# A change to a kernel

A Trainium2 kernel in Tile. Each change is traced through the code before it is run; then its result is given, and at the end why.

## The kernel

This version passes the check below. Parts that the changes do not touch are left out, as marked.

~~~python
from collections import deque
from contextlib import ExitStack
import concourse.bass as bass
import concourse.tile as tile
from concourse import mybir
from concourse._compat import with_exitstack
from concourse.masks import make_identity
F32 = mybir.dt.float32
F32R = mybir.dt.float32r
BF16 = mybir.dt.bfloat16
I32 = mybir.dt.int32
AF = mybir.ActivationFunctionType
ALU = mybir.AluOpType
AX = mybir.AxisListType
PSUM = bass.MemoryType.PSUM
DRAM = bass.MemoryType.DRAM
P = 128
EPS = 1e-5
SLOPE = 0.01
BIG = 1e16
# ... lines 21 to 24 left out
class Background:
    def __init__(self):
        self.queue = deque()
    def add(self, gen):
        self.queue.append(gen)
    def step(self):
        while self.queue:
            try:
                next(self.queue[0])
                return
            except StopIteration:
                self.queue.popleft()
    def drain(self):
        while self.queue:
            self.step()
class Later:
# ... lines 41 to 43 left out
    def add(self, lag, fn, *args):
        self.due.append((self.now + lag, fn, args))
    def step(self):
        self.now += 1
        while self.due and self.due[0][0] <= self.now:
            _, fn, args = self.due.popleft()
            fn(*args)
    def flush(self):
        while self.due:
            _, fn, args = self.due.popleft()
            fn(*args)
# ... lines 55 to 69 left out
):
    nc = tc.nc
    N, DM = x.shape
    H, D = src_proj.shape[1:]
    HD = H * D
    NB = N // P
    KC = DM // P
    HC = HD // P
    W = 512
    RB = W // P
    NW = N // W
    GC = 8
    NG = NB // GC
    RPT = P // H
    assert DM == 512 and HD == 512 and D == 64 and N % 2048 == 0
    const = ctx.enter_context(tc.tile_pool(name="const", bufs=1))
    dram = ctx.enter_context(tc.tile_pool(name="dram", bufs=1, space=DRAM))
    ident = const.tile([P, P], F32, name="ident")
    make_identity(nc, ident)
    identb = const.tile([P, P], BF16, name="identb")
    nc.vector.tensor_copy(identb, ident)
# ... lines 91 to 96 left out
    for i in range(2):
        nc.gpsimd.memset(headb[i * D : (i + 1) * D, i * 16 : (i + 1) * 16], 1.0)
# ... lines 99 to 101 left out
    nc.gpsimd.memset(nbound, -BOUND1)
    d1_d = dram.tile([P, NB, HD], F32, name="d1_d")
    v0_d = dram.tile([HC, P, NB, 2 * D], F32, name="v0_d")
    s_d = dram.tile([NB, P, H], F32, name="s_d")
    t_d = dram.tile([NB * H, P], F32, name="t_d")
    r_d = dram.tile([NB * H, P], F32, name="r_d")
    den_d = dram.tile([2, 4, W], F32, name="den_d")
# ... lines 109 to 117 stand in the diff
    kn = stat.tile([P, NW], F32, name="kn")
    qn = stat.tile([P, NW], F32, name="qn")
    flags = stat.tile([P, 2], I32, name="flags")
    def normed(pool, xt, n):
        mv = pool.tile([P, n, 2], F32, name="mv")
        for j in range(n):
            stats = pool.tile([P, 6], F32, name="stats")
            nc.vector.bn_stats(stats, xt[:, j, :])
            nc.vector.bn_aggr(mv[:, j, :], stats)
        rstd = pool.tile([P, n], F32, name="rstd")
        nc.scalar.activation(rstd, mv[:, :, 1], AF.Sqrt, bias=eps)
        nc.vector.reciprocal(rstd, rstd)
        def block(j):
            t = pool.tile([P, DM], F32, name="hn", bufs=2)
            nc.vector.tensor_scalar(t, xt[:, j, :], mv[:, j, 0:1], rstd[:, j : j + 1], ALU.subtract, ALU.mult)
            return t
        return block
    def rows_of(ap, nb):
        return ap[bass.ts(nb, W), :].rearrange("(r p) d -> p r d", p=P)
    def load_amax(nb, pool):
        for r in range(RB):
            part = pool.tile([P, N // 1024], F32, name="mxp")
            for q in range(N // 1024):
                a = pool.tile([P, 1024], F32, name="mxa")
                nc.sync.dma_start(a, adj[bass.ts(nb * RB + r, P), bass.ts(q, 1024)])
# ... lines 143 to 184 stand in the diff
                    nc.tensor.transpose(tp[:, bass.ts(kc, P)], hn[:, bass.ts(kc, P)], ident)
                hT = pw.tile([P, DM], F32, name="hT")
                nc.scalar.activation(hT, tp, AF.Relu)
                mp = psm.tile([P, HD], F32, name="mp")
                for kc in range(KC):
                    nc.tensor.matmul(
                        mp, lhsT=hT[:, bass.ts(kc, P)], rhs=wt[:, kc, :],
# ... lines 192 to 209 stand in the diff
                d1.rearrange("p r (h d) -> p (r h) d", d=D),
                wexp[:, blk, :].rearrange("p r h -> p (r h)").unsqueeze(2).to_broadcast([P, RB * H, D]),
            )
            for c in range(HC):
                nc.sync.dma_start(v0_d[c][:, blk, :], vs[:, :, bass.ts(c, 2 * D)])
        bg.drain()
        ext = pc.tile([P, P], F32, name="ext")
        nc.gpsimd.memset(ext, 0.0)
        by_head = trg.rearrange("p rb h -> p h rb")
        nc.vector.tensor_reduce(ext[:, 0:H], by_head, AX.X, ALU.max)
        nc.vector.tensor_reduce(ext[:, H : 2 * H], by_head, AX.X, ALU.min)
        nc.vector.tensor_scalar_mul(ext[:, H : 2 * H], ext[:, H : 2 * H], -1.0)
        tp = pst.tile([P, 512], F32, tag="tp", name="etp")
        nc.tensor.transpose(tp[:, :P], ext, ident)
        ecol = pc.tile([P, 1], F32, name="ecol")
        nc.vector.tensor_reduce(ecol, tp[:, :P], AX.X, ALU.max)
        ediag = pc.tile([P, P], F32, name="ediag")
        nc.vector.tensor_scalar_mul(ediag, ident, ecol)
        tp = pst.tile([P, 512], F32, tag="tp", name="ebp")
        nc.tensor.matmul(tp[:, :P], lhsT=ones, rhs=ediag, start=True, stop=True)
        tb = pc.tile([P, 2 * H], F32, name="tb")
        nc.vector.tensor_copy(tb, tp[:, : 2 * H])
        spread = pc.tile([P, H], F32, name="spread")
# ... lines 233 to 240 left out
        tpairs = trg.rearrange("p (m k) h -> p m k h", k=2)
        td = pc.tile([P, NB // 2, H], F32, name="td")
        nc.vector.tensor_sub(td, tpairs[:, :, 0, :], tpairs[:, :, 1, :])
        nc.scalar.activation(wratio, td, AF.Exp, scale=SLOPE)
        tmax = tb[:, :H].unsqueeze(1).to_broadcast([P, NB, H])
        tn = pc.tile([P, NB, H], F32, name="tn")
        nc.vector.tensor_sub(tn, trg, tmax)
        nc.scalar.activation(gexp, tn, AF.Exp, scale=1.0 - SLOPE)
        un = pc.tile([P, NB, H], F32, name="un")
        nc.vector.tensor_add(un, src, tmax)
        nc.vector.tensor_scalar_max(un, un, 0.0)
        rexp = pc.tile([P, NB, H], F32, name="rexp")
        nc.scalar.activation(rexp, un, AF.Exp, scale=SLOPE - 1.0)
        for rows, dst in ((rexp, r_d), (trg, t_d)):
            flat = rows.rearrange("p rb h -> p (rb h)")
            for k in range(NB // RPT):
                tp = pst.tile([P, 512], F32, tag="tp", name="ttp")
                nc.tensor.transpose(tp[:, :P], flat[:, bass.ts(k, P)], ident)
                tt = pw.tile([P, P], F32, name="tt")
# ... lines 260 to 266 stand in the diff
        nc.vector.tensor_scalar(f, amax[:, blk], 1.0, None, ALU.is_le)
# ... lines 268 to 274 stand in the diff
        hns = normed(pw, x1t, RB)
        yield
        hT = ph.tile([P, KC, W], F32, name="hT1")
        for j in range(RB):
            tp = ptp.tile([P, 512], F32, tag="tp", name="h1tp")
            hn = hns(j)
            for kc in range(KC):
# ... lines 282 to 334 stand in the diff
                    np_[r : r + 32, :], lhsT=headb, rhs=sq[:, c, :], start=True, stop=True, tile_position=(0, r)
                )
# ... lines 337 to 347 stand in the diff
                    start=(kc == 0), stop=(kc == KC - 1),
                )
            vst = pw.tile([P, HD], F32, name="vst", bufs=2)
            nc.scalar.copy(vst, mp)
            nc.sync.dma_start(v1_d[:, g, :, c0 + j, :].rearrange("c p d -> p c d"), vst.rearrange("p (c d) -> p c d", c=HC))
            yield
    def reciprocals(pool, dsb, slot):
# ... lines 355 to 362 left out
        rb = pool.tile([P, W], F32, name="rb")
        for i in range(2):
            nc.sync.dma_start(rb[i * D : (i + 1) * D, :], rec[i].partition_broadcast(D))
        return rb
    def layer0():
        with ExitStack() as s:
            pat = s.enter_context(tc.tile_pool(name="f0a", bufs=NB + 2))
            psl = s.enter_context(tc.tile_pool(name="f0s", bufs=2))
            pmx = s.enter_context(tc.tile_pool(name="f0m", bufs=2))
            pv = s.enter_context(tc.tile_pool(name="f0v", bufs=3))
            pr = s.enter_context(tc.tile_pool(name="f0r", bufs=2))
            pp = s.enter_context(tc.tile_pool(name="f0p", bufs=9))
            pu = s.enter_context(tc.tile_pool(name="f0u", bufs=6))
            pe = s.enter_context(tc.tile_pool(name="f0e", bufs=1))
            px = s.enter_context(tc.tile_pool(name="f0x", bufs=2))
            pw = s.enter_context(tc.tile_pool(name="f0w", bufs=1))
# ... lines 379 to 391 stand in the diff
                for m in range(N // 512):
                    sl = psl.tile([P, RB, 512], F32, name="sl")
# ... lines 394 to 399 stand in the diff
                            nc.tensor.transpose(tp[:, bass.ts(r, P)], sl[:, r, bass.ts(j, P)], ident)
                        a = pat.tile([P, W], F32, name="a")
                        nc.scalar.copy(a, tp)
                        at[nb].append(a)
                        yield
            def finish(nb, c, osb, dsb, x1t):
                rec = reciprocals(pe, dsb, c % 2)
                yield
                yield
                nc.vector.tensor_mul(osb, osb, rec)
                yield
                tp = ptp.tile([P, 512], F32, tag="tp", name="otp")
                for r in range(RB):
                    nc.tensor.transpose(tp[:, bass.ts(r, P)], osb[:, bass.ts(r, P)], ident)
                cols = x1t[:, :, bass.ts(c, 2 * D)]
                nc.vector.tensor_add(cols, cols, tp.rearrange("p (r i) -> p r i", r=RB))
                yield
            def row_factors(nb, c):
                rbt = []
                for i in range(2):
                    t = pr.tile([P, W], F32, name="rbt")
                    nc.sync.dma_start(
                        t.rearrange("p (rb n) -> p rb n", n=P),
# ... lines 423 to 432 stand in the diff
                u = pu.tile([P, W], F32, name="u")
                nc.gpsimd.tensor_add(u, q, p1)
                dst.append(u)
            def sums(d, c, us, last):
                for (mm, i), u in us:
                    r = 64 * (mm // 2 % 2) + 32 * i
                    nc.tensor.matmul(
# ... lines 440 to 461 stand in the diff
                    for m in range(NB):
# ... lines 463 to 474 stand in the diff
                            nc.tensor.matmul(
                                o[i * D : (i + 1) * D, :], lhsT=vt[:, m % GC, i * D : (i + 1) * D], rhs=ps[i],
                                start=(m == 0), stop=(m == NB - 1),
                            )
                        if m % 2 == 0:
                            ps0 = ps
                        else:
# ... lines 482 to 506 stand in the diff
            pt = s.enter_context(tc.tile_pool(name="g0t", bufs=2))
            pp = s.enter_context(tc.tile_pool(name="g0p", bufs=2))
            psb = s.enter_context(tc.tile_pool(name="g0s", bufs=2))
            ptr = s.enter_context(tc.tile_pool(name="g0tr", bufs=2, space=PSUM))
            po = s.enter_context(tc.tile_pool(name="g0o", bufs=2, space=PSUM))
            v = pk.tile([P, NB, HD], F32, name="v")
            nc.sync.dma_start(v, d1_d)
            with tc.For_i(0, NB, 1) as rb:
                a = pa.tile([P, N], F32, name="a")
                nc.sync.dma_start(a, adj[bass.ds(rb * P, P), :])
                sc = psb.tile([P, 1, H], F32, name="sc")
                nc.sync.dma_start(sc, s_d[bass.ds(rb, 1), :, :].rearrange("r p h -> p r h"))
                xt = psb.tile([P, DM], F32, name="xt")
                nc.sync.dma_start(xt, x[bass.ds(rb * P, P), :])
                am = psb.tile([P, 1], F32, name="am")
                nc.vector.tensor_reduce(am, a, AX.X, ALU.max)
                nc.sync.dma_start(am_d[bass.ds(rb, 1), :].rearrange("r p -> p r"), am)
                for h in range(H):
                    nm2 = psb.tile([P, 2], F32, name="nm2")
                    sm2 = psb.tile([P, 2], F32, name="sm2")
                    t = pt.tile([P, N], F32, name="t")
                    nc.sync.dma_start(
                        t.rearrange("p (rb n) -> p rb n", n=P),
# ... lines 530 to 544 left out
                    o = po.tile([P, D], F32, name="go")
                    for q in range(N // 512):
                        tr = ptr.tile([P, 512], F32, name="tr")
                        for j in range(4):
                            nc.tensor.transpose(tr[:, bass.ts(j, P)], t[:, bass.ds(q * 512 + j * P, P)], ident)
                        pT = pp.tile([P, 512], F32, name="pT")
                        nc.scalar.copy(pT, tr)
                        for j in range(4):
                            mb = q * 4 + j
                            nc.tensor.matmul(
                                o, lhsT=pT[:, bass.ts(j, P)], rhs=v[:, mb, bass.ts(h, D)],
                                start=(mb == 0), stop=(mb == NB - 1),
                            )
                    den = psb.tile([P, 1], F32, name="gden")
                    nc.vector.tensor_reduce(den, sm2, AX.X, ALU.add)
                    nc.vector.reciprocal(den, den)
                    cols = xt[:, bass.ts(h, D)]
                    nc.vector.scalar_tensor_tensor(cols, o, den, cols, ALU.mult, ALU.add)
                nc.sync.dma_start(x1_d[bass.ds(rb * P, P), :], xt)
            nc.sync.dma_start(amax, am_d.rearrange("r p -> p r"))
        with ExitStack() as s:
            px = s.enter_context(tc.tile_pool(name="g0x", bufs=2))
# ... lines 567 to 578 stand in the diff
        layer0()
    with cmp0.Else():
        layer0_general()
    l0.close()
    with ExitStack() as s:
        pg = s.enter_context(tc.tile_pool(name="gd", bufs=1))
        pgp = s.enter_context(tc.tile_pool(name="gdp", bufs=1, space=PSUM))
        km = pg.tile([P, 1], F32, name="km")
        qm = pg.tile([P, 1], F32, name="qm")
        nc.vector.tensor_reduce(km, kn, AX.X, ALU.max)
        nc.vector.tensor_reduce(qm, qn, AX.X, ALU.max)
        nc.vector.tensor_mul(km, km, qm)
        ok = pg.tile([P, 1], F32, name="ok")
        nc.vector.tensor_scalar(ok, km, BOUND1 * BOUND1 * D, None, ALU.is_le)
        cnt = pgp.tile([P, 512], F32, name="cnt")
        nc.tensor.matmul(cnt[:, 0:1], lhsT=ones, rhs=ok, start=True, stop=True)
        nc.vector.tensor_scalar(ok, cnt[:, 0:1], P - 0.5, None, ALU.is_ge)
# ... lines 596 to 609 stand in the diff
            pd = s.enter_context(tc.tile_pool(name="f1dn", bufs=1, space=PSUM))
            ptp = s.enter_context(tc.tile_pool(name="f1tp", bufs=2, space=PSUM))
            wot = pc.tile([P, HC, DM], F32, name="wot")
            nc.sync.dma_start(wot, wo.rearrange("h d o -> (h d) o").rearrange("(c p) o -> p c o", p=P))
            top = pc.tile([P, NB], F32, name="top")
            nc.vector.tensor_scalar(top, amax, 1.0, -1.0, ALU.max, ALU.add)
            nc.vector.tensor_scalar_mul(top, top, BIG)
            bg = Background()
# ... lines 618 to 645 stand in the diff
                yield
                nc.vector.tensor_mul(att[:, c, :], osb, rec)
                yield
            def output(nb, att):
                for j in range(RB):
                    xt = pe.tile([P, DM], F32, name="xo")
                    nc.sync.dma_start(xt, x1_d[bass.ts(nb * RB + j, P), :])
                    tp = ptp.tile([P, 512], F32, tag="tp", name="wtp1")
                    for c in range(HC):
                        nc.tensor.matmul(
                            tp, lhsT=att[:, c, bass.ts(j, P)], rhs=wot[:, c, :], start=(c == 0), stop=(c == HC - 1)
                        )
                    nc.vector.tensor_add(xt, xt, tp)
                    nc.sync.dma_start(out[bass.ts(nb * RB + j, P), :], xt)
                    yield
            dm = [[] for _ in range(NW + 1)]
            NP = NB // 2
            state = {}
# ... lines 664 to 674 stand in the diff
                kt, vt = state["kv"]
                qt = state["q"]
                es = []
                for i in range(2):
                    sc = psc.tile([P, 2, W], F32, name="sc1")
# ... lines 680 to 686 stand in the diff
                    nc.vector.tensor_add(e, sc, dm[nb][cp // 2][:, 2 * (cp % 2) : 2 * (cp % 2) + 2, :])
                    nc.scalar.activation(e, e, AF.Exp, bias=nbound)
                    u = pu.tile([P, W], F32, name="u")
                    nc.gpsimd.tensor_add(u, e[:, 0, :], e[:, 1, :])
                    es.append((e, u))
                return nb, c, cp, vt, es
# ... lines 693 to 695 left out
            def sums(d, four, cp):
                for r, u in four:
                    nc.tensor.matmul(
                        d[r : r + 32, :], lhsT=ones[:, :32], rhs=u,
                        start=(cp < 4), stop=(cp == NP - 1), tile_position=(0, r),
                    )
            def close(nb, c, o, d):
                if c == 0:
                    state["att"] = pa.tile([P, HC, W], F32, name="att")
                osb = pe.tile([P, W], F32, name="osb1")
                nc.scalar.copy(osb, o)
                dsb = pe.tile([P, W], F32, name="dsb1")
                nc.scalar.copy(dsb, d)
                bg.add(finish(nb, c, osb, dsb, state["att"]))
                if c == HC - 1:
                    bg.add(output(nb, state["att"]))
            def values(nb, c, cp, vt, es):
# ... lines 713 to 726 left out
                us.append([es[0][1], es[1][1]])
                if len(us) == 2:
                    late.add(1, join, us)
                    for i in range(2):
                        state["four"].append((64 * (cp // 2 % 2) + 32 * i, us[0][i]))
                    state["us"] = []
                if cp % 4 == 3:
                    late.add(2, sums, d, state["four"], cp)
                    state["four"] = []
                if cp == NP - 1:
                    late.add(2, close, nb, c, o, d)
            for _ in penalties(0):
                pass
            pending = None
            for nb in range(NW):
                nxt = penalties(nb + 1) if nb + 1 < NW else None
                for c in range(HC):
                    for cp in range(NP):
                        sc = scores(nb, c, cp)
                        if pending is not None:
                            values(*pending)
# ... lines 748 to 754 stand in the diff
                        pass
            values(*pending)
            late.flush()
            bg.drain()
    def layer1_general():
        CH = 1024
        NCH = N // CH
        with ExitStack() as s:
            kv = s.enter_context(tc.tile_pool(name="g1kv", bufs=1))
            kT = kv.tile([P, HC, N], F32, name="kT")
            vv = kv.tile([P, NB, HD], F32, name="vv")
            with ExitStack() as s2:
                pc = s2.enter_context(tc.tile_pool(name="g1c", bufs=1))
                pw = s2.enter_context(tc.tile_pool(name="g1w", bufs=1))
                pb = s2.enter_context(tc.tile_pool(name="g1b", bufs=1))
                pst = s2.enter_context(tc.tile_pool(name="g1t", bufs=2, space=PSUM))
                psm = s2.enter_context(tc.tile_pool(name="g1m", bufs=4, space=PSUM))
                ws = []
                for nm_, w in (("wk", wks), ("wq", wqs), ("wv", wvs)):
                    wt = pc.tile([P, KC, HD], F32, name=nm_)
                    for h in range(H):
                        nc.sync.dma_start(wt[:, :, bass.ts(h, D)], w[h].rearrange("(kc p) d -> p kc d", p=P))
                    ws.append(wt)
                wk, wq, wv = ws
                for nb in range(NW):
                    hT = pb.tile([P, KC, W], F32, name="ghT")
                    xt = pb.tile([P, RB, DM], F32, name="gxt")
                    nc.sync.dma_start(xt, rows_of(x1_d, nb))
                    hns = normed(pw, xt, RB)
                    for j in range(RB):
                        tp = pst.tile([P, KC, P], F32, name="gtp")
# ... lines 786 to 789 left out
                    for c in range(HC):
                        for w, kind in ((wk, 0), (wq, 1)):
                            mp = psm.tile([P, W], F32, tag="mp", name="gmp")
                            for kc in range(KC):
                                nc.tensor.matmul(
                                    mp, lhsT=w[:, kc, bass.ts(c, P)], rhs=hT[:, kc, :],
# ... lines 796 to 803 left out
                    for j in range(RB):
                        mp = psm.tile([P, W], F32, tag="mp", name="gmpv")
                        for kc in range(KC):
                            nc.tensor.matmul(
                                mp, lhsT=hT[:, kc, bass.ts(j, P)], rhs=wv[:, kc, :],
# ... lines 809 to 811 left out
            pk = s.enter_context(tc.tile_pool(name="g1k", bufs=1))
            psb = s.enter_context(tc.tile_pool(name="g1s", bufs=1))
            pp = s.enter_context(tc.tile_pool(name="g1p", bufs=2))
            psc = s.enter_context(tc.tile_pool(name="g1sc", bufs=2, space=PSUM))
            ptr = s.enter_context(tc.tile_pool(name="g1tr", bufs=2, space=PSUM))
            po = s.enter_context(tc.tile_pool(name="g1o", bufs=2, space=PSUM))
            wot = pk.tile([P, HC, DM], F32, name="gwot")
            nc.sync.dma_start(wot, wo.rearrange("h d o -> (h d) o").rearrange("(c p) o -> p c o", p=P))
            with tc.For_i(0, NB, 1) as rb:
                pen = pk.tile([P, N], F32, name="pen")
                nc.sync.dma_start(pen, adj[bass.ds(rb * P, P), :])
                blk = psb.tile([P, P], F32, name="eblk")
# ... lines 824 to 833 left out
                xt = psb.tile([P, DM], F32, name="gxo")
                nc.sync.dma_start(xt, x1_d[bass.ds(rb * P, P), :])
                att = psb.tile([P, HD], F32, name="gatt")
                for h in range(H):
# ... lines 838 to 841 left out
                    for c in range(NCH):
                        sc = psc.tile([P, CH], F32, name="gsc")
# ... lines 844 to 899 left out
def kernel(**inputs):
# ... lines 901 to 907 left out
    for name in _INS:
        a = _np.ascontiguousarray(inputs[name])
        arrays[f"in_{name}_dram"] = a
        args.append(nc.dram_tensor(f"in_{name}_dram", a.shape, _mybir.dt.from_np(a.dtype), kind="ExternalInput").ap())
    shape = tuple(inputs["x"].shape)
    args.append(nc.dram_tensor("out_0_dram", shape, F32, kind="ExternalOutput").ap())
# ... lines 914 to 917 left out
~~~

## The check

Each version is built for the chip and then run in the instruction-level simulator with its race detector on. The run must end, and the outputs must be finite and agree with the reference within bounds. A version can fail by a data race, a semaphore race, a deadlock, NaN or inf, wrong values, a read of memory that it has not written, or a refusal by the build. The simulator fills memory that was never written with NaN and refuses most reads of bytes that still belong to an earlier tile. Tile gives a tile its slot at its first write; tiles of one tag take their slots in the order in which the code first writes them, while other ready work may be reordered; a deadlock over slots is found when the kernel is built. The race detector takes semaphore waits and drains, with what follows from them, as order. Queue order serves between TensorE's matmuls and transposes, except in the row-tile case below; on another engine it does not order a compute instruction's write after an earlier compute instruction's read, whatever the distance. It also counts as data races, when nothing orders them, two engines on one PSUM bank and 32-partition quadrant, reads included; two matmuls from different row tiles of one tiling mode into one bank and quadrant; and two Pool instructions in which different Q7 cores both read or both write the same 16 partitions, the cores being counted from each operand's start partition. A wait on an engine's compute instruction covers its earlier compute instructions. Most reads of SBUF or PSUM bytes last written under another tensor's name are refused, padding included.

## Change 1, to the kernel above

~~~diff
--- before.py
+++ after.py
@@ -109,9 +109,10 @@
     rec_d = dram.tile([2, 2, W], F32, name="rec_d")
     am_d = dram.tile([NB, P], F32, name="am_d")
     x1_d = dram.tile([N, DM], F32, name="x1_d")
-    k_d = dram.tile([HC, NG, P, GC // 2, 2, 2 * P], F32, name="k_d")
+    k_d = dram.tile([HC, NG, P, 2, GC // 2, 2 * P], F32, name="k_d")
     v1_d = dram.tile([HC, NG, P, GC, 2 * D], F32, name="v1_d")
-    q_d = dram.tile([NW, HC, P, 2, 2, W], F32, name="q_d")
+    q_d = dram.tile([NW, HC, P, 2, W], F32, name="q_d")
+    w1_d = dram.tile([3, P, KC, HD], F32, name="w1_d")
     qg_d = dram.tile([P, HC, N], F32, name="qg_d")
     stat = ctx.enter_context(tc.tile_pool(name="stat", bufs=1))
     amax = stat.tile([P, NB], F32, name="amax")
@@ -143,42 +144,28 @@
                 nc.vector.tensor_reduce(part[:, q : q + 1], a, AX.X, ALU.max)
                 yield
             nc.vector.tensor_reduce(amax[:, nb * RB + r : nb * RB + r + 1], part, AX.X, ALU.max)
-    l0 = ExitStack()
-    keep = l0.enter_context(tc.tile_pool(name="l0keep", bufs=1))
-    wexp = keep.tile([P, NB, H], F32, name="wexp")
-    gexp = keep.tile([P, NB, H], F32, name="gexp")
-    wratio = keep.tile([P, NB // 2, H], F32, name="wratio")
-    with ExitStack() as s0:
-        pc = s0.enter_context(tc.tile_pool(name="p0c", bufs=1))
-        pw = s0.enter_context(tc.tile_pool(name="p0", bufs=3))
-        pb = s0.enter_context(tc.tile_pool(name="p0b", bufs=2))
-        pst = s0.enter_context(tc.tile_pool(name="p0t", bufs=3, space=PSUM))
-        psm = s0.enter_context(tc.tile_pool(name="p0m", bufs=3, space=PSUM))
+    def features(pc, pw, pb, pst, psm):
         wn = pc.tile([P, HC, DM], F32, name="wn")
         nc.sync.dma_start(wn, w0.rearrange("(c p) i -> p c i", p=P))
         bb = pc.tile([P, HD], F32, name="bb")
-        proj = pc.tile([P, 2, HD], F32, name="proj")
-        src = pc.tile([P, NB, H], F32, name="src")
-        trg = pc.tile([P, NB, H], F32, name="trg")
+        xts = {}
+        def load(nb):
+            xts[nb] = pb.tile([P, RB, DM], F32, name="xt")
+            nc.sync.dma_start(xts[nb], rows_of(x, nb))
+        load(0)
+        nc.sync.dma_start(bb, b0.partition_broadcast(P))
         wt = pc.tile([P, KC, HD], F32, name="wt")
         for kc in range(KC):
             tp = pst.tile([P, 512], F32, tag="tp", name="wtp")
             for c in range(HC):
                 nc.tensor.transpose(tp[:, bass.ts(c, P)], wn[:, c, bass.ts(kc, P)], ident)
             nc.scalar.copy(wt[:, kc, :], tp)
-        bg = Background()
-        bg.add(load_amax(0, pb))
         for nb in range(NW):
-            xt = pb.tile([P, RB, DM], F32, name="xt")
-            nc.sync.dma_start(xt, rows_of(x, nb))
-            if nb == 0:
-                nc.sync.dma_start(bb, b0.partition_broadcast(P))
-                nc.sync.dma_start(proj[:, 0, :], src_proj.rearrange("x h d -> (x h d)").partition_broadcast(P))
-                nc.sync.dma_start(proj[:, 1, :], trg_proj.rearrange("x h d -> (x h d)").partition_broadcast(P))
-            hns = normed(pw, xt, RB)
+            if nb + 1 < NW:
+                load(nb + 1)
+            hns = normed(pw, xts[nb], RB)
             d1 = pb.tile([P, RB, HD], F32, name="d1")
             for j in range(RB):
-                rb = nb * RB + j
                 tp = pst.tile([P, 512], F32, tag="tp", name="htp")
                 hn = hns(j)
                 for kc in range(KC):
@@ -192,18 +179,44 @@
                         start=(kc == 0), stop=(kc == KC - 1),
                     )
                 nc.vector.tensor_add(d1[:, j, :], mp, bb)
+            yield nb, d1
+    l0 = ExitStack()
+    keep = l0.enter_context(tc.tile_pool(name="l0keep", bufs=1))
+    wexp = keep.tile([P, NB, H], F32, name="wexp")
+    gexp = keep.tile([P, NB, H], F32, name="gexp")
+    wratio = keep.tile([P, NB // 2, H], F32, name="wratio")
+    with ExitStack() as s0:
+        pc = s0.enter_context(tc.tile_pool(name="p0c", bufs=1))
+        pw = s0.enter_context(tc.tile_pool(name="p0", bufs=3))
+        pb = s0.enter_context(tc.tile_pool(name="p0b", bufs=2))
+        pst = s0.enter_context(tc.tile_pool(name="p0t", bufs=3, space=PSUM))
+        psm = s0.enter_context(tc.tile_pool(name="p0m", bufs=3, space=PSUM))
+        for k, w in enumerate((wks, wqs, wvs)):
+            for kc in range(KC):
+                nc.scalar.dma_start(
+                    w1_d[k, :, kc, :].rearrange("p (h d) -> p h d", d=D),
+                    w[:, bass.ts(kc, P), :].rearrange("h p d -> p h d"),
+                )
+        src = pc.tile([P, NB, H], F32, name="src")
+        trg = pc.tile([P, NB, H], F32, name="trg")
+        proj = pc.tile([P, 2, HD], F32, name="proj")
+        bg = Background()
+        bg.add(load_amax(0, pb))
+        for nb, d1 in features(pc, pw, pb, pst, psm):
+            if nb == 0:
+                nc.sync.dma_start(proj[:, 0, :], src_proj.rearrange("x h d -> (x h d)").partition_broadcast(P))
+                nc.sync.dma_start(proj[:, 1, :], trg_proj.rearrange("x h d -> (x h d)").partition_broadcast(P))
+            blk = slice(nb * RB, (nb + 1) * RB)
+            for j in range(RB):
                 pr = pw.tile([P, 2, HD], F32, name="pr")
                 for s in range(2):
                     nc.gpsimd.tensor_mul(pr[:, s, :], d1[:, j, :], proj[:, s, :])
                 for s, dst in ((0, src), (1, trg)):
                     nc.vector.tensor_reduce(
-                        dst[:, rb, :], pr[:, s, :].rearrange("p (h d) -> p h d", d=D), AX.X, ALU.add
+                        dst[:, nb * RB + j, :], pr[:, s, :].rearrange("p (h d) -> p h d", d=D), AX.X, ALU.add
                     )
                 bg.step()
-                bg.step()
-            blk = slice(nb * RB, (nb + 1) * RB)
             nc.scalar.activation(wexp[:, blk, :], trg[:, blk, :], AF.Exp, scale=SLOPE)
-            nc.sync.dma_start(d1_d[:, blk, :], d1)
             vs = pb.tile([P, RB, HD], F32, name="vs")
             nc.vector.tensor_mul(
                 vs.rearrange("p r (h d) -> p (r h) d", d=D),
@@ -260,7 +273,7 @@
                 nc.vector.tensor_copy(tt, tp[:, :P])
                 nc.sync.dma_start(dst[bass.ts(k, P), :], tt)
         nc.sync.dma_start(s_d.rearrange("rb p h -> p rb h"), src)
-    def projections(nb, x1t, pw, pwt, ph, ptp, pmm):
+    def projections(nb, x1t, pw, pwt, ph, ptp):
         nc.sync.dma_start(rows_of(x1_d, nb), x1t)
         blk = slice(nb * RB, (nb + 1) * RB)
         f = pw.tile([P, RB], F32, name="f")
@@ -268,7 +281,7 @@
         fd = pw.tile([P, RB, P], BF16, name="fd")
         for r in range(RB):
             nc.vector.tensor_scalar_mul(fd[:, r, :], identb, f[:, r : r + 1])
-        mp = pmm.tile([P, W], F32, tag="mm", name="mpf")
+        mp = ptp.tile([P, 512], F32, tag="tp", name="mpf")
         nc.tensor.matmul(mp, lhsT=onesb, rhs=fd.rearrange("p r n -> p (r n)"), start=True, stop=True)
         fb = pw.tile([P, W], F32, name="fb")
         nc.scalar.copy(fb, mp)
@@ -282,53 +295,39 @@
                 nc.tensor.transpose(tp[:, bass.ts(kc, P)], hn[:, bass.ts(kc, P)], ident)
             nc.scalar.activation(hT[:, :, bass.ts(j, P)], tp.rearrange("p (k n) -> p k n", k=KC), AF.Relu)
             yield
-        def weights(w):
+        def weights(k):
             wt = pwt.tile([P, KC, HD], F32, name="w1")
-            for kc in range(KC):
-                nc.sync.dma_start(
-                    wt[:, kc, :].rearrange("p (h d) -> p h d", d=D),
-                    w[:, bass.ts(kc, P), :].rearrange("h p d -> p h d"),
-                )
+            nc.sync.dma_start(wt, w1_d[k])
             return wt
-        for kind, w in enumerate((wks, wqs)):
-            wt = weights(w)
+        for kind in range(2):
+            wt = weights(kind)
             sq = pw.tile([P, HC, W], BF16, name="sq")
             yield
             for c in range(HC):
-                mp = pmm.tile([P, W], F32, tag="mm", name="mpk")
+                mp = ptp.tile([P, 512], F32, tag="tp", name="mpk")
                 for kc in range(KC):
                     nc.tensor.matmul(
                         mp, lhsT=wt[:, kc, bass.ts(c, P)], rhs=hT[:, kc, :],
                         start=(kc == 0), stop=(kc == KC - 1),
                     )
                 nc.scalar.activation(sq[:, c, :], mp, AF.Square)
-                hi = pw.tile([P, W], F32R, name="hi")
-                lo = pw.tile([P, W], F32R, name="lo")
+                hl = pw.tile([P, 2, W], F32R, name="hl")
                 if kind == 0:
-                    nc.scalar.copy(hi, mp)
-                    nc.vector.tensor_sub(lo, mp, hi.bitcast(F32))
+                    nc.scalar.copy(hl[:, 0, :], mp)
+                    nc.vector.tensor_sub(hl[:, 1, :], mp, hl[:, 0, :].bitcast(F32))
+                    g, cp = (nb * RB) // GC, ((nb * RB) % GC) // 2
+                    nc.sync.dma_start(
+                        k_d[c, g, :, :, cp : cp + RB // 2, :],
+                        hl.bitcast(F32).rearrange("p t (k n) -> p t k n", n=2 * P),
+                    )
                 else:
                     qf = pw.tile([P, W], F32, name="qf")
                     nc.vector.scalar_tensor_tensor(qf, mp, 1.0 / D**0.5, fb, ALU.mult, ALU.mult)
-                    nc.scalar.copy(hi, qf)
-                    nc.vector.tensor_sub(lo, qf, hi.bitcast(F32))
-                for i in range(2):
-                    rows = slice(i * D, (i + 1) * D)
-                    for part, t in enumerate((hi, lo)):
-                        if kind == 0:
-                            g, cp = (nb * RB) // GC, ((nb * RB) % GC) // 2
-                            nc.sync.dma_start(
-                                k_d[c, g, part * D : (part + 1) * D, cp : cp + RB // 2, i, :],
-                                t[rows, :].bitcast(F32).rearrange("p (k n) -> p k n", n=2 * P),
-                            )
-                        else:
-                            for half in range(2):
-                                nc.sync.dma_start(
-                                    q_d[nb, c, half * D : (half + 1) * D, i, part, :],
-                                    t[rows, :].bitcast(F32),
-                                )
+                    nc.scalar.copy(hl[:, 0, :], qf)
+                    nc.vector.tensor_sub(hl[:, 1, :], qf, hl[:, 0, :].bitcast(F32))
+                    nc.sync.dma_start(q_d[nb, c], hl.bitcast(F32))
                 yield
-            np_ = pmm.tile([P, W], F32, tag="mm", name="mpn")
+            np_ = ptp.tile([P, 512], F32, tag="tp", name="mpn")
             for c in range(HC):
                 r = 32 * c
                 nc.tensor.matmul(
@@ -337,11 +336,11 @@
             nrm = kn if kind == 0 else qn
             nc.vector.tensor_reduce(nrm[:, nb : nb + 1], np_, AX.X, ALU.max)
             yield
-        wt = weights(wvs)
+        wt = weights(2)
         yield
         g, c0 = (nb * RB) // GC, (nb * RB) % GC
         for j in range(RB):
-            mp = pmm.tile([P, W], F32, tag="mm", name="mpv")
+            mp = ptp.tile([P, 512], F32, tag="tp", name="mpv")
             for kc in range(KC):
                 nc.tensor.matmul(
                     mp, lhsT=hT[:, kc, bass.ts(j, P)], rhs=wt[:, kc, :],
@@ -379,13 +378,12 @@
             pwt = s.enter_context(tc.tile_pool(name="f0wt", bufs=1))
             ph = s.enter_context(tc.tile_pool(name="f0h", bufs=1))
             ptp = s.enter_context(tc.tile_pool(name="f0tp", bufs=2, space=PSUM))
-            pmm = s.enter_context(tc.tile_pool(name="f0mm", bufs=1, space=PSUM))
             prb = s.enter_context(tc.tile_pool(name="f0rb", bufs=3, space=PSUM))
-            po = s.enter_context(tc.tile_pool(name="f0o", bufs=1, space=PSUM))
+            po = s.enter_context(tc.tile_pool(name="f0o", bufs=2, space=PSUM))
             pd = s.enter_context(tc.tile_pool(name="f0d", bufs=1, space=PSUM))
             bg = Background()
             late = Later()
-            def masks(nb):
+            def masks(nb, pieces=True):
                 blk = slice(nb * RB, (nb + 1) * RB)
                 nmax = pe.tile([P, RB], F32, name="nmax")
                 nc.vector.tensor_scalar_mul(nmax, amax[:, blk], -1.0)
@@ -394,6 +392,8 @@
                     nc.sync.dma_start(sl, adj[bass.ts(nb, W), bass.ts(m, 512)].rearrange("(r p) m -> p r m", p=P))
                     for r in range(RB):
                         nc.scalar.activation(sl[:, r, :], sl[:, r, :], AF.Exp, bias=nmax[:, r : r + 1])
+                        if pieces:
+                            yield
                     for j in range(4):
                         tp = ptp.tile([P, 512], F32, tag="tp", name="atp")
                         for r in range(RB):
@@ -423,10 +423,12 @@
                         r_d.rearrange("(rb h) n -> h rb n", h=H)[2 * c + i, nb * RB : (nb + 1) * RB, :]
                         .partition_broadcast(P),
                     )
-                    tp = prb.tile([P, W], F32, name="rbp")
-                    nc.scalar.copy(tp, t)
-                    rbt.append(tp)
+                    rbt.append(t)
                 return rbt
+            def to_psum(t):
+                tp = prb.tile([P, W], F32, name="rbp")
+                nc.scalar.copy(tp, t)
+                return tp
             def presum(dst, h, m, p0, p1):
                 q = pu.tile([P, W], F32, name="q", bufs=2)
                 nc.scalar.mul(q, p0, wratio[:, m // 2, h : h + 1])
@@ -440,22 +442,24 @@
                         d[r : r + 32, :], lhsT=wexp[:, mm, 2 * c + i : 2 * c + i + 1].to_broadcast([P, 32]),
                         rhs=u[0], start=(mm < 4), stop=last, tile_position=(0, r),
                     )
-            def close(nb, c, o, d, x1t):
-                osb = pe.tile([P, W], F32, name="osb")
-                nc.scalar.copy(osb, o)
+            def close(nb, c, osb, d, x1t):
                 dsb = pe.tile([P, W], F32, name="dsb")
                 nc.scalar.copy(dsb, d)
                 bg.add(finish(nb, c, osb, dsb, x1t))
             at = [[] for _ in range(NW + 1)]
-            bg.add(load_amax(1, pmx))
-            for _ in masks(0):
+            mx = Background()
+            mx.add(load_amax(1, pmx))
+            rbt = row_factors(0, 0)
+            rbp = [to_psum(rbt[0])]
+            for _ in masks(0, False):
                 pass
             for nb in range(NW):
                 x1t = px.tile([P, RB, DM], F32, name="x1t")
                 nc.sync.dma_start(x1t, rows_of(x, nb))
                 nxt = masks(nb + 1) if nb + 1 < NW else None
                 for c in range(HC):
-                    rbt = row_factors(nb, c)
+                    rbp.append(to_psum(rbt[1]))
+                    rb0, rb1 = rbp
                     o = po.tile([P, W], F32, name="o")
                     d = pd.tile([P, W], F32, name="d")
                     us = []
@@ -463,12 +467,16 @@
                         if m % GC == 0:
                             vt = pv.tile([P, GC, 2 * D], F32, name="vt")
                             nc.sync.dma_start(vt, v0_d[c][:, m : m + GC, :])
+                        if m == NB // 4 and (c + 1 < HC or nb + 1 < NW):
+                            rbt = row_factors(nb + (c + 1) // HC, (c + 1) % HC)
+                        if m == NB - 4 and (c + 1 < HC or nb + 1 < NW):
+                            rbp = [to_psum(rbt[0])]
                         ps = []
                         for i in range(2):
                             h = 2 * c + i
                             p_ = pp.tile([P, W], F32, name="p")
                             nc.vector.scalar_tensor_tensor(
-                                p_, rbt[i], gexp[:, m, h : h + 1], at[nb][m], ALU.max, ALU.mult
+                                p_, (rb0, rb1)[i], gexp[:, m, h : h + 1], at[nb][m], ALU.max, ALU.mult
                             )
                             ps.append(p_)
                         for i in range(2):
@@ -482,25 +490,41 @@
                             for i in range(2):
                                 us.append(((m, i), []))
                                 presum(us[-1][1], 2 * c + i, m, ps0[i], ps[i])
-                            bg.step()
                         if m % 4 == 3:
                             late.add(4, sums, d, c, us, m == NB - 1)
                             us = []
                         if m == NB - 1:
-                            late.add(4, close, nb, c, o, d, x1t)
+                            osb = pe.tile([P, W], F32, name="osb", bufs=2)
+                            nc.scalar.copy(osb, o)
+                            late.add(4, close, nb, c, osb, d, x1t)
+                        if c < HC - 1 and m % 3 == 2 or c == HC - 1 and m % 8 == 7:
+                            bg.step()
+                        if m % 8 == 4:
+                            mx.step()
                         if c == HC - 1 and nxt is not None and m > 0:
-                            next(nxt)
+                            next(nxt, None)
+                            next(nxt, None)
                         late.step()
                 if nxt is not None:
                     for _ in nxt:
                         pass
-                late.flush()
+                bg.drain()
+                mx.drain()
                 if nb + 2 < NW:
-                    bg.add(load_amax(nb + 2, pmx))
-                bg.add(projections(nb, x1t, pw, pwt, ph, ptp, pmm))
+                    mx.add(load_amax(nb + 2, pmx))
+                late.add(0, lambda nb=nb, x1t=x1t: bg.add(projections(nb, x1t, pw, pwt, ph, ptp)))
+            late.flush()
             bg.drain()
     def layer0_general():
         HALF = N // 2
+        with ExitStack() as s:
+            pc = s.enter_context(tc.tile_pool(name="g0pc", bufs=1))
+            pw = s.enter_context(tc.tile_pool(name="g0pw", bufs=2))
+            pb = s.enter_context(tc.tile_pool(name="g0pb", bufs=2))
+            pst = s.enter_context(tc.tile_pool(name="g0pt", bufs=2, space=PSUM))
+            psm = s.enter_context(tc.tile_pool(name="g0pm", bufs=2, space=PSUM))
+            for nb, d1 in features(pc, pw, pb, pst, psm):
+                nc.sync.dma_start(d1_d[:, nb * RB : (nb + 1) * RB, :], d1)
         with ExitStack() as s:
             pk = s.enter_context(tc.tile_pool(name="g0k", bufs=1))
             pa = s.enter_context(tc.tile_pool(name="g0a", bufs=1))
@@ -567,12 +591,11 @@
             pw = s.enter_context(tc.tile_pool(name="g0w", bufs=1))
             pwt = s.enter_context(tc.tile_pool(name="g0wt", bufs=2))
             ph = s.enter_context(tc.tile_pool(name="g0h", bufs=1))
-            ptp = s.enter_context(tc.tile_pool(name="g0tp", bufs=2, space=PSUM))
-            pmm = s.enter_context(tc.tile_pool(name="g0mm", bufs=2, space=PSUM))
+            ptp = s.enter_context(tc.tile_pool(name="g0tp", bufs=4, space=PSUM))
             for nb in range(NW):
                 x1t = px.tile([P, RB, DM], F32, name="gx1t")
                 nc.sync.dma_start(x1t, rows_of(x1_d, nb))
-                for _ in projections(nb, x1t, pw, pwt, ph, ptp, pmm):
+                for _ in projections(nb, x1t, pw, pwt, ph, ptp):
                     pass
     go0 = nc.values_load(flags[0:1, 0:1], min_val=0, max_val=1)
     with tc.If(go0 > 0) as cmp0:
@@ -596,14 +619,15 @@
         nc.vector.tensor_copy(flags[:, 1:2], ok)
     def layer1():
         with ExitStack() as s:
-            pdm = s.enter_context(tc.tile_pool(name="f1d", bufs=N // 512 + 4))
-            psl = s.enter_context(tc.tile_pool(name="f1s", bufs=2))
+            pdm = s.enter_context(tc.tile_pool(name="f1d", bufs=2 * N // 512))
+            psl = s.enter_context(tc.tile_pool(name="f1s", bufs=4))
+            psb = s.enter_context(tc.tile_pool(name="f1b", bufs=2))
             pk = s.enter_context(tc.tile_pool(name="f1k", bufs=2))
             pq = s.enter_context(tc.tile_pool(name="f1q", bufs=2))
             pp = s.enter_context(tc.tile_pool(name="f1p", bufs=6))
             pe = s.enter_context(tc.tile_pool(name="f1e", bufs=2))
             pa = s.enter_context(tc.tile_pool(name="f1at", bufs=2))
-            pu = s.enter_context(tc.tile_pool(name="f1u", bufs=12))
+            pu = s.enter_context(tc.tile_pool(name="f1u", bufs=10))
             pc = s.enter_context(tc.tile_pool(name="f1c", bufs=1))
             psc = s.enter_context(tc.tile_pool(name="f1sc", bufs=2, space=PSUM))
             po = s.enter_context(tc.tile_pool(name="f1o", bufs=1, space=PSUM))
@@ -618,28 +642,25 @@
             late = Later()
             def penalties(nb):
                 for m in range(N // 512):
-                    sl = psl.tile([P, RB, 512], F32, name="sl1")
-                    nc.sync.dma_start(sl, adj[bass.ts(nb, W), bass.ts(m, 512)].rearrange("(r p) m -> p r m", p=P))
-                    if m == nb:
-                        for r in range(RB):
-                            diag = sl[:, r, bass.ts(r, P)]
-                            nc.vector.tensor_max(diag, diag, ident)
-                    nc.vector.tensor_scalar(sl, sl, 0.0, -1.0, ALU.max, ALU.add)
-                    sb = psl.tile([P, RB, 512], BF16, name="sb")
-                    yield
+                    sb = psb.tile([P, RB, 512], BF16, name="sb")
                     for r in range(RB):
                         rb = nb * RB + r
-                        nc.vector.tensor_scalar(
-                            sb[:, r, :], sl[:, r, :], BIG, top[:, rb : rb + 1], ALU.mult, ALU.subtract
-                        )
+                        sl = psl.tile([P, 512], F32, name="sl1")
+                        nc.sync.dma_start(sl, adj[bass.ts(rb, P), bass.ts(m, 512)])
+                        if m == nb:
+                            diag = sl[:, bass.ts(r, P)]
+                            nc.vector.tensor_max(diag, diag, ident)
+                        nc.vector.tensor_scalar(sl, sl, 0.0, -1.0, ALU.max, ALU.add)
+                        nc.vector.tensor_scalar(sb[:, r, :], sl, BIG, top[:, rb : rb + 1], ALU.mult, ALU.subtract)
+                        yield
                     t = pdm.tile([P, 4, W], BF16, name="dm")
+                    dm[nb].append(t)
                     for j in range(4):
                         tp = ptp.tile([P, 512], BF16, tag="tp", name="ptp")
                         for r in range(RB):
                             nc.tensor.transpose(tp[:, bass.ts(r, P)], sb[:, r, bass.ts(j, P)], identb)
                         nc.scalar.copy(t[:, j, :], tp)
-                    dm[nb].append(t)
-                    yield
+                        yield
             def finish(nb, c, osb, dsb, att):
                 rec = reciprocals(pe, dsb, c % 2)
                 yield
@@ -664,11 +685,18 @@
             def scores(nb, c, cp):
                 if cp == 0:
                     qt = state["q"] = pq.tile([P, 2, 2, W], F32R, name="qt")
-                    nc.sync.dma_start(qt.bitcast(F32), q_d[nb, c])
+                    for half in range(2):
+                        nc.sync.dma_start(
+                            qt[half * D : (half + 1) * D].bitcast(F32), q_d[nb, c].rearrange("(i d) t n -> d i t n", i=2)
+                        )
                 g, l = cp // (GC // 2), cp % (GC // 2)
                 if l == 0:
-                    kt = pk.tile([P, GC // 2, 2, 2 * P], F32R, name="kt")
-                    nc.sync.dma_start(kt.bitcast(F32), k_d[c, g])
+                    kt = pk.tile([P, 2, GC // 2, 2 * P], F32R, name="kt")
+                    for part in range(2):
+                        nc.sync.dma_start(
+                            kt[part * D : (part + 1) * D].bitcast(F32),
+                            k_d[c, g, :, part, :, :].rearrange("(i d) k n -> d i k n", i=2),
+                        )
                     vt = pk.tile([P, GC, 2 * D], F32, name="vt1")
                     nc.sync.dma_start(vt, v1_d[c, g])
                     state["kv"] = kt, vt
@@ -680,7 +708,7 @@
                     for k in range(2):
                         for part in range(2):
                             nc.tensor.matmul(
-                                sc[:, k, :], lhsT=kt[:, l, i, bass.ts(k, P)], rhs=qt[:, i, 1 - part, :],
+                                sc[:, k, :], lhsT=kt[:, i, l, bass.ts(k, P)], rhs=qt[:, i, 1 - part, :],
                                 start=(part == 0), stop=(part == 1),
                             )
                     e = pp.tile([P, 2, W], F32, name="e")
@@ -748,7 +776,7 @@
                         pending = sc
                         bg.step()
                         late.step()
-                        if nxt is not None and (c == 2 and cp % 2 == 0 or c == 3 and cp % 2 == 1 and cp > 2):
+                        if nxt is not None:
                             next(nxt, None)
                 if nxt is not None:
                     for _ in nxt:
~~~

### Trace

**1. Diff, in order.**
- DRAM: `k_d` and `q_d` are reshaped, and `w1_d` is new.
- Phase 0 becomes the generator `features`; weights are copied to `w1_d` on the scalar queue; `bg` steps once per block instead of twice.
- `projections` moves its PSUM tiles from `pmm` to `ptp`, merges `hi`/`lo` into `hl`, and loads weights from `w1_d`.
- `layer0`: `po` goes to 2 buffers, `masks` gains yields, `row_factors` is split from `to_psum`, `osb` gets 2 buffers, `load_amax` moves to its own queue `mx`, and the step rates change.
- `layer0_general` recomputes `d1_d` through `features`.
- `layer1`: `penalties` works in smaller pieces, pools are resized, and the `kt`/`qt` layout and loads change.

**2. Is everything in `w1_d`, `k_d` and `q_d` written before it is read, at the same index?** `w1_d[k, :, kc, :]` is written for k = 0..2 and every kc in phase 0, so `w1_d[k]` is whole before `weights(k)`.
For keys, `hl` as "p t (k n)" gives [128, 2, 2, 256], matching `k_d[c, g, :, :, cp : cp + RB // 2, :]`. The read `k_d[c, g, :, part, :, :]` as "(i d) k n -> d i k n" is [64, 2, 4, 256] and fills `kt[part * D : (part + 1) * D]`. The matmul uses `kt[:, i, l, ...]`: rows part*64+d, head i, as before.
`qt` receives `q_d[nb, c]` as [64, 2, 2, 512] in both halves, so `qt[:, i, 1 - part, :]` keeps its meaning. The layouts agree.

**3. PSUM in layer 0.** `ptp` 2 + `prb` 3 + `po` 2 + `pd` 1 = 8 banks, exactly the eight that the Trainium skill gives each partition. In the general projection pass `ptp` takes 4. Both fit.

**4. Do the row factor tiles rotate safely?** `rbp` begins with `to_psum(rbt[0])`, and `to_psum(rbt[1])` follows at the head of c. At m = NB-4 a third tile is made for the next c while `rb0, rb1` are live, using all 3 slots. The fourth, at the next c's head, reuses `rb0`, whose last read is at m = NB-1, earlier in the code. `row_factors` at m = NB/4 reuses the SBUF tiles, both already copied. Slots suffice.

**5. Do `a` tiles of the next block run ahead of their slots?** `pat` has NB+2 slots, so tile k of block nb+1 needs the release of `at[nb][k-2]`. Per four tiles `masks` yields eight times: four after exponentials, four after tiles. At step m the calls are numbers 2m-1 and 2m. Tile 4g falls on call 8g+5, m = 4g+3; tile 4g+3 on call 8g+8, m = 4g+4. The tile needing `at[nb][4g+1]` is written at 4g+4, after its last read at 4g+1. The last two calls fall in `for _ in nxt`. No slot cycle arises here.

**6. When is `amax` for block nb+1 ready?** `masks(nb + 1)` is a generator, so its body starts at the first `next(nxt, None)`, under `c == HC - 1 and nxt is not None and m > 0`: c = 3, m = 1. Its first instruction is `nc.vector.tensor_scalar_mul(nmax, amax[:, blk], -1.0)`, reading four columns.

The writer is `load_amax(1, pmx)`, now in `mx`. It yields once per q: 4 * N/1024 yields, with the `amax` column reduce for r emitted on the step after that r's last yield. Column r = 3 therefore needs step 4 * N/1024 + 1.

`mx` is stepped only by `if m % 8 == 4: mx.step()`. That is NB/8 = N/1024 steps per c.

With N = 4096: NB = 32, N/1024 = 4. Steps come at m = 4, 12, 20, 28.
- c = 0: steps 1-4, the four parts of r = 0.
- c = 1: steps 5-8; step 5 writes `amax` column 4, then the parts of r = 1.
- c = 2: steps 9-12; step 9 writes column 5, then the parts of r = 2.
- c = 3, m = 1: `nmax` reads columns 4..7. Columns 6 and 7 are written by steps 13 and 17.

Step 13 comes at c = 3, m = 4, and step 17 only in `mx.drain()`. N cancels: three quarters of the yields are done for any N.

**7. Does anything else write columns 6 and 7 first?** `load_amax(0, pb)` covers columns 0..3. `amax` is allocated without a memset in the printed lines. The `nc.sync.dma_start(amax, ...)` belongs to `layer0_general`, the other branch. The old code queued `load_amax(1, ...)` on `bg`, stepped at every odd m: 48 steps by c = 3, which was enough. Dependencies follow code order, so the later reduce is ordered after this read instead of before it. On every schedule the read takes bytes never written.

The tile lives in `stat`, open throughout, so no earlier tile's data is involved: the bytes are the NaN fill. `nmax` columns 2 and 3 depend on those bytes, then the `AF.Exp` rows with that bias, then the `a` tiles and `x1`.

**8. Can the build stop earlier on `dsb`?** `dsb` in `pe` has one buffer, `d` one bank. `close(nb, 1)` at c = 2, m = 3 needs `dsb` of c = 0, whose `finish` sits behind `projections(nb-1)`. With NB = 32 the queue holds 4 + 22 steps before it, and steps at m % 3 == 2 give 9 + 10 + 10 by the end of c = 2. `finish(nb, 0)` starts near c = 2, m = 23; `finish(nb, 1)` reads its `dsb` at about c = 3, m = 15. Neither first piece takes a `tp` tile in the printed lines, so the stall resolves.

With NB = 16 only 16 steps occur in a block, `projections` would run into the drain, and its `tp` tiles would be first written after `atp` tiles that wait on it: a possible cycle. N is not printed; pools sized at NB+2 with most scratch at one buffer suggest the larger size. Lines 355-362 are left out.

**9. Remaining places.** The lag-0 lambda stands behind `close` in the first-in-first-out queue, so `finish(nb, 3)` enters `bg` before `projections(nb)`. `x1t` has 2 buffers, and `bg.drain()` ends block nb's projections before block nb+2 loads. In `penalties` the per-row parts of `sb` are written before the transposes read them. These hold.

**10. Weighing.** The certain fault is step 6: for each block after the first, `nmax` reads two `amax` columns that no instruction has written yet. The slot cycle of step 8 depends on an unprinted size and ranks below it. The forecast is a failure at the read of unwritten `amax` bytes, which appears as NaN if only the value is noticed.

Verdict before the run: it reads memory that it has not written, or goes out of bounds (chance of passing: 4 in 100).

### Result

The version read memory that it had not written, or went out of bounds.

~~~text
RuntimeError: Attempt to read data for sbuf tensor amax_96 (id: 13) accessed memory that's partially uninitialized
~~~

## Trying a fix

Step 6 found it: `amax_96` is `amax`, whose last two columns for the next block are unwritten at `nmax`. At N = 4096 seventeen `mx` steps must precede c = 3, m = 1, but only twelve do. The repair raises the `mx` rate and keeps the separate queue.

~~~diff
--- before.py
+++ after.py
@@ -500,5 +500,5 @@
                         if c < HC - 1 and m % 3 == 2 or c == HC - 1 and m % 8 == 7:
                             bg.step()
-                        if m % 8 == 4:
+                        if m % 4 == 0:
                             mx.step()
                         if c == HC - 1 and nxt is not None and m > 0:
~~~

The rate gives NB/4 steps per c, so 3*NB/4 before c = 3, against NB/2 + 1 needed: 24 against 17 at NB = 32, and 12 against 9 at NB = 16. No pool grows, and `load_amax` takes no PSUM tile, so slot cycles look unlikely. The main risk is a second fault, in the new layer 1 layouts, which the early stop hid. Chance of passing: 87 in 100.

The patched version passed the check.

The run confirms the step count, and no second fault showed at the size tested; the patched version was not run on a chip. The patch cures the fault: all `amax` reduces for the next block are now emitted before `nmax`. It keeps the separate queue and gives up only the slower rate of `load_amax`. The late `mx.drain()` finds nothing left to do. No other printed place needs the same mend.

## Why change 1 failed

The deciding rule, no read of memory before a write, is the check's. Tile orders accesses as written, so a reduce placed later in the code gives the read no wait. Before the change, `bg` was stepped at every odd m with `load_amax(1, pmx)` first. The code shows a chip would take leftover bytes as the `AF.Exp` bias: NaN there would not cancel in normalisation.

The trace in hindsight. Steps 6 and 7 decided it and hold. One false detail: step 8's "at c = 2, m = 3". `late.add(4, ...)` is followed by `late.step()` in the same iteration, so `close` fires at m = 2; its 26 queued steps and c = 3, m = 15 stand. The patched version leaves the `bg` rates alone, so its pass clears the `dsb` doubt for the size tested, not for NB = 16 if that was not it. Step 8 rested on an unprinted N and admitted the left-out lines of `reciprocals`.

To carry over. When a generator that fills a shared tile moves to its own queue with a new step rate, count its steps up to the first instruction that reads the tile, including the final write that follows the last yield. A drain placed after that read cannot help.
